# Attention window schedule: residual subtractions split into steps of their own, a staged copy of the transposed keys, and re-spaced next-batch and finish steps over the three-bank PSUM ring

A Trainium2 kernel in raw Bass, reviewed for correctness before it was run.

## The reference

~~~python
import numpy as np
import jax
import jax.numpy as jnp
def _softmax(x, axis=-1):
    return jax.nn.softmax(x, axis=axis)
def _gelu(x):
    return jax.nn.gelu(x, approximate=True)
def _silu(x):
    return jax.nn.silu(x)
def _sigmoid(x):
    return jax.nn.sigmoid(x)
def _layernorm(x, axis=-1, eps=1e-05):
    m = jnp.mean(x, axis=axis, keepdims=True)
    v = jnp.var(x, axis=axis, keepdims=True)
    return (x - m) / jnp.sqrt(v + eps)
def _scatter_add(tgt, idx, src, axis=0):
    return tgt.at[idx].add(src)
def _segment_sum(src, seg, n):
    return jax.ops.segment_sum(src, seg, n)
kernel_name = 'mk_prb_d1_jaxref_r8_a1d580'
def setup_inputs(seed: int=0):
    np.random.seed(seed)
    _w = jnp.asarray
    def _L0_attn_setup():
        import jax, jax.numpy as jnp
        import numpy as np
        N_EMBED = 256
        N_HEAD = 16
        HEAD_DIM = N_EMBED // N_HEAD
        BATCH, SEQ = (2, 256)
        def _rotate_half(t):
            d = t.shape[-1] // 2
            x1, x2 = (t[..., :d], t[..., d:])
            return jnp.concatenate([-x2, x1], axis=-1)
        key = jax.random.key(seed)
        k1, k2, k3 = jax.random.split(key, 3)
        x = jax.random.normal(k1, (BATCH, SEQ, N_EMBED), dtype=jnp.float32)
        w_attn = jax.random.normal(k2, (N_EMBED, (N_HEAD + 2) * HEAD_DIM), dtype=jnp.float32) * N_EMBED ** (-0.5)
        w_out = jax.random.normal(k3, (N_EMBED, N_EMBED), dtype=jnp.float32) * N_EMBED ** (-0.5)
        return {'x': x, 'w_attn': w_attn, 'w_out': w_out}
    _L0_attn_in = _L0_attn_setup()
    def _L0_ffn_setup():
        import jax, jax.numpy as jnp
        import numpy as np
        TOP_K = 8
        NUM_EXPERTS = 32
        key = jax.random.key(seed)
        k1, k2, k3, k4, k5 = jax.random.split(key, 5)
        B, S, D, M, E = (4, 128, 256, 96, NUM_EXPERTS)
        return {'hidden_states': jax.random.normal(k1, (B, S, D), dtype=jnp.float32), 'gate_kernel': jax.random.normal(k2, (D, E), dtype=jnp.float32) * 0.02, 'gate_proj': jax.random.normal(k3, (E, D, M), dtype=jnp.float32) * 0.02, 'up_proj': jax.random.normal(k4, (E, D, M), dtype=jnp.float32) * 0.02, 'down_proj': jax.random.normal(k5, (E, M, D), dtype=jnp.float32) * 0.02}
    _L0_ffn_in = _L0_ffn_setup()
    _d = {'L0_attn_x': _L0_attn_in['x'], 'L0_attn_w_attn': _L0_attn_in['w_attn'], 'L0_attn_w_out': _L0_attn_in['w_out'], 'L0_ffn_gate_kernel': _L0_ffn_in['gate_kernel'], 'L0_ffn_gate_proj': _L0_ffn_in['gate_proj'], 'L0_ffn_up_proj': _L0_ffn_in['up_proj'], 'L0_ffn_down_proj': _L0_ffn_in['down_proj']}
    _x0 = _d['L0_attn_x']
    _d['L0_attn_x'] = jax.random.normal(jax.random.fold_in(jax.random.key(seed), 1), (4, 512, 256), dtype=_x0.dtype)
    del _x0
    return _d
def reference(L0_attn_x, L0_attn_w_attn, L0_attn_w_out, L0_ffn_gate_kernel, L0_ffn_gate_proj, L0_ffn_up_proj, L0_ffn_down_proj):
    def _L0_attn_ref(x, w_attn, w_out):
        import jax, jax.numpy as jnp
        import numpy as np
        N_EMBED = 256
        N_HEAD = 16
        HEAD_DIM = N_EMBED // N_HEAD
        BATCH, SEQ = (2, 256)
        def _rotate_half(t):
            d = t.shape[-1] // 2
            x1, x2 = (t[..., :d], t[..., d:])
            return jnp.concatenate([-x2, x1], axis=-1)
        B, T, E = x.shape
        H, hd = (N_HEAD, HEAD_DIM)
        qkv = x @ w_attn
        q = qkv[..., :H * hd].reshape(B, T, H, hd).transpose(0, 2, 1, 3)
        k = qkv[..., H * hd:(H + 1) * hd].reshape(B, T, 1, hd).transpose(0, 2, 1, 3)
        v = qkv[..., (H + 1) * hd:].reshape(B, T, 1, hd).transpose(0, 2, 1, 3)
        pos = 10000.0 ** ((-2.0 * jnp.arange(0, hd, 2, dtype=jnp.float32) - 1.0) / hd)
        angles = jnp.arange(T, dtype=jnp.float32)[:, None] * pos[None, :]
        rot = jnp.concatenate([angles, angles], axis=-1)
        cos, sin = (jnp.cos(rot), jnp.sin(rot))
        q = q * cos + _rotate_half(q) * sin
        k = k * cos + _rotate_half(k) * sin
        scores = jnp.matmul(q, jnp.swapaxes(k, -1, -2)) * hd ** (-0.5)
        attn = jax.nn.softmax(scores, axis=-1)
        out = jnp.matmul(attn, v)
        out = out.transpose(0, 2, 1, 3).reshape(B, T, E)
        return out @ w_out
    def _L0_ffn_ref(hidden_states, gate_kernel, gate_proj, up_proj, down_proj):
        import jax, jax.numpy as jnp
        import numpy as np
        TOP_K = 8
        NUM_EXPERTS = 32
        B, S, D = hidden_states.shape
        T = B * S
        x2d = hidden_states.reshape(T, D)
        router_logits = x2d @ gate_kernel
        routing_weights = jax.nn.softmax(router_logits, axis=-1)
        routing_weights, selected_experts = jax.lax.top_k(routing_weights, TOP_K)
        routing_weights = routing_weights / jnp.sum(routing_weights, axis=-1, keepdims=True)
        flat_experts = selected_experts.reshape(-1)
        sort_idx = jnp.argsort(flat_experts)
        token_rows = sort_idx // TOP_K
        sorted_inputs = jnp.take(x2d, token_rows, axis=0)
        group_sizes = jnp.bincount(flat_experts, length=NUM_EXPERTS).astype(jnp.int32)
        w0 = jax.lax.ragged_dot(sorted_inputs, gate_proj, group_sizes, preferred_element_type=jnp.float32)
        w1 = jax.lax.ragged_dot(sorted_inputs, up_proj, group_sizes, preferred_element_type=jnp.float32)
        inter = jax.nn.silu(w0) * w1
        expert_out = jax.lax.ragged_dot(inter, down_proj, group_sizes, preferred_element_type=jnp.float32)
        unsorted = jnp.take(expert_out, jnp.argsort(sort_idx), axis=0)
        per_token = unsorted.reshape(T, TOP_K, D)
        output = jnp.einsum('BKE,BK->BE', per_token.astype(jnp.float32), routing_weights.astype(jnp.float32))
        return output.reshape(B, S, D)
    x = L0_attn_x
    xn = _layernorm(x, axis=-1)
    x = x + _L0_attn_ref(xn, L0_attn_w_attn, L0_attn_w_out) + _L0_ffn_ref(xn, L0_ffn_gate_kernel, L0_ffn_gate_proj, L0_ffn_up_proj, L0_ffn_down_proj)
    return x
_drawn_inputs = setup_inputs
def setup_inputs(seed=0):
    import zlib
    import numpy as np
    out = dict(_drawn_inputs(seed))
    spreads = {}
    factors = {'L0_ffn_gate_kernel': 8.0,
     'L0_ffn_gate_proj': 8.0,
     'L0_ffn_up_proj': 8.0,
     'L0_ffn_down_proj': 8.0,
     'L0_attn_w_out': 2.686}
    for name, (base, spread) in spreads.items():
        noise = np.random.default_rng([zlib.crc32(name.encode()), seed]).standard_normal(out[name].shape)
        drawn = base * np.exp(spread * noise) if base else spread * noise
        out[name] = jnp.asarray(drawn.astype(out[name].dtype))
    for name, factor in factors.items():
        out[name] = (out[name] * factor).astype(out[name].dtype)
    return out
~~~

## The kernel before

This version passed the check below.

Parts that the change does not touch are left out, as marked.

~~~python
from contextlib import ExitStack
import numpy as np
import concourse.bass as bass
from concourse import mybir
F32 = mybir.dt.float32
F32R = mybir.dt.float32r
BF16 = mybir.dt.bfloat16
FP16 = mybir.dt.float16
ALU = mybir.AluOpType
ACT = mybir.ActivationFunctionType
AX = mybir.AxisListType
P = 128
NB, T, D = 4, 512, 256
BLK = T // P
DC = D // P
H, HD = 16, 16
HALF = HD // 2
NQK = (H + 1) * HD
NQKV = (H + 2) * HD
E, M, TOPK = 32, 96, 8
NPROJ = NQKV + E
HID = E * M
NCH = HID // P
GE = 4
GH = GE * M
GC = GH // P
NG = E // GE
HS = 64
KS = 3 * HD
KM = KS + 2
PAIRS = H // 2
VW = 32
SCALE = HD ** -0.5
EPS = 1e-5
RINGS = 3
RING_OFF = ("norm", "xn", "rope", "split", "route", "exp", "pv", "m", "div", "next")
def prologue_steps():
    steps = ["norm", "xn", "xT0", "xT1", "proj0", "proj1", "proj2", "proj3", "rope0", "rope1", "rope2", "split0",
             "kT", "qT0", "qT1"]
    steps += [f"S0.{s}" for s in range(2 * BLK)] + ["m0", "split1", "qT2", "route0"]
    steps += [f"S1.{s}" for s in range(2 * BLK)]
    steps.insert(steps.index("S1.5"), "qmT0")
    for n in (1, 2, 3):
        steps.insert(steps.index(f"S1.{2 * n}"), f"route{n}")
    return [(0, name) for name in steps + ["wT", "next"]]
PREPARE = {(0, 1): ["norm"], (0, 5): ["xn"], (1, 3): ["xT0", "xT1"], (1, 6): ["proj0", "proj1"], (2, 3): ["proj2", "proj3"],
           (2, 5): ["rope0"], (2, 7): ["rope1"], (3, 2): ["rope2"], (3, 1): ["route0"], (3, 4): ["route1"],
           (3, 6): ["route2"], (4, 1): ["route3"], (4, 2): ["split0"], (5, 3): ["wT"], (5, 7): ["kT"],
           (6, 6): ["split1"]}
FINISH = {(1, 6): ["oT0"], (1, 7): ["oT1"], (2, 6): ["out0"], (3, 6): ["out1"]}
def window_plan(first=False, last=False):
    def pair(u):
        return u // PAIRS, u % PAIRS
    slots = []
    for u in range(PAIRS):
        (ds, ps), (dq, pq), (dm, pm), (dp, pp), (dt, pt) = (pair(u + n) for n in (2, 3, 1, -1, -2))
        at = {0: [(0, "exp0"), (0, "exp1")], 1: [(dp, f"pv{pp}.0")], 2: [(dt, f"turn{pt}")],
              3: [(0, "exp2"), (0, "exp3"), (dt, f"div{pt}")], 4: [(dm, f"qmT{pm}")], 5: [(dp, f"pv{pp}.1")], 7: [(dq, f"qT{pq}")]}
        steps = []
        for n in range(2 * BLK):
            before = at.get(n, []) if n in (0, 3) else []
            if n == 0:
                before = [(dm, f"m{pm}")] + before
            steps += before + [(ds, f"S{ps}.{n}")] + ([] if before else at.get(n, []))
            steps += [(1, name) for name in PREPARE.get((u, n), [])]
            steps += [(-1, name) for name in FINISH.get((u, n), [])]
        if u == PAIRS - 1:
            steps.append((1, "next"))
        slots.append([(ahead, name) for ahead, name in steps
                      if not (first and ahead < 0) and not (last and ahead > 0)])
    return slots
def on_ring(name):
    return not name.startswith(RING_OFF)
def ring_order(steps, banks=None):
    order, uses = {}, [0] * RINGS
    for place, step in enumerate(st for st in steps if on_ring(st[1])):
        bank = banks[step][0] if banks else place % RINGS
        order[step] = bank, uses[bank], place
        uses[bank] += 1
    return order, uses
PROLOGUE = prologue_steps()
EPILOGUE = [(-1, name) for name in "turn6 div6 pv7.0 pv7.1 turn7 div7 oT0 oT1 out0 out1".split()]
FIRST_PLAN, PLAN, LAST_PLAN = window_plan(first=True), window_plan(), window_plan(last=True)
ORDER0, USES0 = ring_order(PROLOGUE)
ORDER, USES = ring_order(sum(PLAN, []))
FIRST_ORDER, FIRST_USES = ring_order(sum(FIRST_PLAN, []), ORDER)
LAST_ORDER, LAST_USES = ring_order(sum(LAST_PLAN, []))
END_ORDER, END_USES = ring_order(EPILOGUE)
USED0 = [USES0[i] + FIRST_USES[i] - USES[i] for i in range(RINGS)]
ALL_USES = [USED0[i] + USES[i] * (NB - 1) + LAST_USES[i] + END_USES[i] for i in range(RINGS)]
def program(nc, x, w_attn, w_out, gate_kernel, gate_proj, up_proj, down_proj, cos, sin, ident, sel, out):
    down_rows = down_proj.rearrange("e m d -> (e m) d")
    xT_dram = nc.dram_tensor("xT_spill", (NB, P, 2 * DC * T), F32, kind="Internal").ap()
    acc_dram = nc.dram_tensor("acc_spill", (NB, P, BLK * D), F32, kind="Internal").ap()
    with ExitStack() as ctx:
        def sb(name, shape, dt=F32, where=ctx):
            return where.enter_context(nc.sbuf_tensor(name, shape, dt))
        def psum(name, shape):
            return ctx.enter_context(nc.psum_tensor(name, shape, F32))
        def sems(names):
            return [ctx.enter_context(nc.semaphore(name)) for name in names.split()]
# ... lines 102 to 110 left out
        wa_hi, wa_lo = (sb(n, [P, DC, NPROJ], F32R, ph1) for n in ("wa_hi", "wa_lo"))
        wo_hi, wo_lo = (sb(n, [P, DC, D], F32R, ph1) for n in ("wo_hi", "wo_lo"))
        xs = sb("xs", [P, BLK, D], where=ph1)
        xn = sb("xn", [P, BLK, D], where=ph1)
        bn = sb("bn", [P, BLK, 6], where=ph1)
        mv = sb("mv", [P, BLK, 2], where=ph1)
        veps = sb("veps", [P, BLK], where=ph1)
        rstd = sb("rstd", [P, BLK], where=ph1)
        mhalf = sb("mhalf", [P, BLK], where=ph1)
        xT = sb("xT", [P, 2, DC, T], F32R, ph1)
        qkv = sb("qkv", [P, BLK, NPROJ], where=ph1)
        rot_c = sb("rot_c", [P, BLK, NQK], where=ph1)
        rot_s = sb("rot_s", [P, BLK, NQK], where=ph1)
        qa = sb("qa", [P, BLK, H, HS], where=ph1)
        ka = sb("ka", [P, BLK, 2, HS], where=ph1)
        kT_new = sb("kT_new", [P, T], F32R, ph1)
        kT_cur = sb("kT_cur", [P, T], F32R, ph1)
        v_new = sb("v_new", [P, BLK, VW], where=ph1)
        v_cur = sb("v_cur", [P, BLK, VW], where=ph1)
        qT = sb("qT", [P, 2, T], F32R, ph1)
        qmT = sb("qmT", [P, 2, T], F32R, ph1)
        nmax = sb("nmax", [P, 2, BLK, 2], where=ph1)
        lmax = sb("lmax", [P, BLK], where=ph1)
        ex = sb("ex", [P, BLK, E], where=ph1)
        top8 = sb("top8", [P, BLK, TOPK], where=ph1)
        rest = sb("rest", [P, BLK, E], where=ph1)
        nsum = sb("nsum", [P, BLK], where=ph1)
        nrec = sb("nrec", [P, BLK], where=ph1)
        wgt = sb("wgt", [P, BLK, E], where=ph1)
        w3 = sb("w3", [P, BLK, 3 * E], BF16, ph1)
        probs = sb("probs", [P, 2, BLK, 2, T], where=ph1)
# ... lines 142 to 144 left out
        o_tok = sb("o_tok", [P, BLK, D], where=ph1)
        oT = sb("oT", [P, 2, DC, T], F32R, ph1)
        acc = sb("acc", [P, BLK, D], where=ph1)
        ph1.close()
# ... lines 149 to 151 left out
        act_g = sb("act_g", [P, 2, T])
        hid = sb("hid", [P, 2, T])
        h_hi, h_lo = sb("h_hi", [P, 2, T], F32R), sb("h_lo", [P, 2, T], F32R)
        dT = sb("dT", [P, DC, T])
        acc2 = sb("acc2", [P, BLK, D])
        ring = [psum(f"ring{i}", [P, T]) for i in range(RINGS)]
        sT = [psum(f"sT{i}", [P, 2, T]) for i in range(2)]
        pv = psum("pv", [P, T])
        gate_ps, up_ps, down_ps, wgt_ps, turn_ps = ring, (sT[0][:, 0, :], sT[0][:, 1, :]), sT[1], pv, ring[2]
        consts_in, w_in, wa_hi_done, wo_hi_done, wa_split, wo_split, fixed, identb_done = sems(
            "consts_in w_in wa_hi_done wo_hi_done wa_split wo_split fixed identb_done")
        (waited_apart,) = sems("waited_apart")
        x_in, bn_done, mv_done, veps_done, rstd_done, xn_done, xThi_done, xT_out = sems(
            "x_in bn_done mv_done veps_done rstd_done xn_done xThi_done xT_out")
        ring_full, ring_taken = (sems(" ".join(f"ring_{what}{i}" for i in range(RINGS))) for what in ("full", "taken"))
        rotc_done, rots_done, rot_done, qhi_done, qa_done, khi_done, ka_done, v_done, kT_cur_done, v_cur_done = sems(
            "rotc_done rots_done rot_done qhi_done qa_done khi_done ka_done v_done kT_cur_done v_cur_done")
        lmax_done, lsub_done, ex_done, top8_done, rest_done, nsum_done, nrec_done, selneg_done, wgt_done = sems(
            "lmax_done lsub_done ex_done top8_done rest_done nsum_done nrec_done selneg_done wgt_done")
        w3a_done, w3r_done, w3b_done, w3_done, mhi_done, m_done = sems(
            "w3a_done w3r_done w3b_done w3_done mhi_done m_done")
        (ov_done,) = sems("ov_done")
        sT_full, exp_done, pv_full, pvs_done, orec_done, norm_done, oThi_done = sems(
            "sT_full exp_done pv_full pvs_done orec_done norm_done oThi_done")
        acc_in, acc_out = sems("acc_in acc_out")
        stage_in = sems("stage_in0 stage_in1 stage_in2")
        hi_done, lo_done = sems("hi_done lo_done")
        xT2_in, acc2_in, gate_full, up_full, wps_full, silu_done, gu_done, hid_done, hhi_done, hlo_done = sems(
            "xT2_in acc2_in gate_full up_full wps_full silu_done gu_done hid_done hhi_done hlo_done")
        down_used, dT_done, turn_full, turn_taken, out_done = sems(
            "down_used dT_done turn_full turn_taken out_done")
        PRO = (ORDER0, lambda bank: 0, 0)
        def middle(b, back):
            return ORDER, lambda bank: USES[bank] * b + (USED0[bank] - USES[bank] * back), back
        def win_at(b):
# ... lines 187 to 193 left out
            return middle(b, 0), middle(b, 1)
        def ring_use(win, ahead, name):
            for order_, before, back in win:
                if (ahead + back, name) in order_:
                    bank, n, _ = order_[ahead + back, name]
                    return bank, before(bank) + n
            raise KeyError(name)
        def ring_wait(eng, which, win, ahead, names, but=None):
            latest = {}
            for name in sorted(names.split(), key=lambda name: next(
# ... lines 204 to 229 left out
        W_HILO = {"g": (g_hi, g_lo), "u": (u_hi, u_lo), "d": (d_hi, d_lo)}
# ... lines 231 to 241 left out
        def _(sp):
# ... lines 243 to 268 left out
            def spill_xT(win, j, ahead):
                ring_wait(sp, ring_taken, win, ahead, "xT0 xT1")
                sp.dma_start(row(xT_dram, j), xT[:].rearrange("p a c t -> p (a c t)").bitcast(F32)).then_inc(xT_out, 16)
            def spill_acc(i):
                ring_wait(sp, ring_taken, win_at(i + 1), -1, "out0 out1")
                sp.dma_start(row(acc_dram, i), acc[:].rearrange("p b d -> p (b d)")).then_inc(acc_out, 16)
            sp.dma_start(xs[:], tok(x, 0)).then_inc(x_in, 16)
# ... lines 276 to 330 left out
        def _(pool):
# ... lines 332 to 340 left out
            k_both = rc[:, :, H, :].unsqueeze(2).to_broadcast([P, BLK, 2, HD])
            def table(which, lo, hi):
                return cs[:, which, :, lo:hi].unsqueeze(2).to_broadcast([P, BLK, H + 1, hi - lo])
            def step(win, b, u, j, ahead, name):
                if name == "norm":
                    wait_apart(pool, mv_done, BLK * j + BLK)
                    nc.gpsimd.tensor_scalar(veps[:], mv[:, :, 1], EPS, None, ALU.add).then_inc(veps_done, 1)
                    pool.wait_ge(veps_done, j + 1)
                    pool.wait_ge(xn_done, BLK * j)
# ... lines 350 to 352 left out
                elif name == "rope0":
                    ring_wait(pool, ring_taken, win, ahead, "proj0 proj1 proj2 proj3")
                    pool.wait_ge(qhi_done, 4 * j)
                    pool.wait_ge(qa_done, 2 * j)
                    nc.gpsimd.tensor_tensor(rc, xv, table(0, 0, HD), ALU.mult).then_inc(rotc_done, 1)
                elif name == "rope1":
                    nc.gpsimd.tensor_tensor(rs[:, :, :, 0:HALF], xv[:, :, :, HALF:HD], table(1, 0, HALF),
                                            ALU.mult).then_inc(rots_done, 1)
                    nc.gpsimd.tensor_tensor(rs[:, :, :, HALF:HD], xv[:, :, :, 0:HALF], table(1, HALF, HD),
                                            ALU.mult).then_inc(rots_done, 1)
                elif name == "rope2":
                    pool.wait_ge(rotc_done, j + 1)
                    pool.wait_ge(rots_done, 2 * j + 2)
                    nc.gpsimd.tensor_tensor(rot_c[:], rot_c[:], rot_s[:], ALU.add).then_inc(rot_done, 1)
                elif name == "split0" or name == "split1":
                    half = int(name[5:])
                    if half == 0:
                        wait_apart(pool, rot_done, j + 1)
                        nc.gpsimd.tensor_copy(ka[:, :, :, 0:HD].bitcast(F32R), k_both).then_inc(khi_done, 1)
                        nc.gpsimd.tensor_copy(ka[:, :, :, 2 * HD:3 * HD].bitcast(F32R), k_both).then_inc(khi_done, 1)
                        pool.wait_ge(khi_done, 2 * j + 2)
                        nc.gpsimd.tensor_tensor(ka[:, :, :, HD:2 * HD].bitcast(F32R), k_both, ka[:, :, :, 0:HD],
                                                ALU.subtract).then_inc(ka_done, 1)
                    q, parts = rotated(half)
                    pool.wait_ge(qhi_done, 4 * j + 2 * half + 2)
                    nc.gpsimd.tensor_tensor(parts[:, :, :, 2 * HD:3 * HD].bitcast(F32R), q, parts[:, :, :, 0:HD],
                                            ALU.subtract).then_inc(qa_done, 1)
                    if half and u is None:
                        split_wo()
                elif name.startswith("m"):
# ... lines 383 to 388 left out
                    for bank, k in latest.items():
                        pool.wait_ge(ring_taken[bank], k + 1)
                    pool.sem_inc(waited_apart, 1)
                    nc.gpsimd.tensor_copy(m_hi.bitcast(F32R), nmax[:, p % 2, :, :]).then_inc(mhi_done, 1)
# ... lines 393 to 413 left out
            def split_group(n):
                raw, hi, lo = group_at(n)
                pool.wait_ge(hi_done, n + 1)
                nc.gpsimd.tensor_tensor(lo, raw, hi.bitcast(F32), ALU.subtract).then_inc(lo_done, 1)
            def split_wa():
                pool.wait_ge(wa_hi_done, 1)
# ... lines 420 to 441 left out
        def _(act):
            def take(win, ahead, name, dst, src=None):
                bank, n = ring_use(win, ahead, name)
                act.wait_ge(ring_full[bank], n + 1)
                nc.scalar.activation(dst, ring[bank][:] if src is None else src(ring[bank]), ACT.Copy
                                     ).then_inc(ring_taken[bank], 1)
            def step(win, b, u, j, ahead, name):
                if name.startswith("xT"):
# ... lines 450 to 452 left out
                    act.wait_ge(xT_out, 16 * j)
                    nc.scalar.activation(xT[:, 0, c, :], ring[bank][:], ACT.Copy).then_inc(xThi_done, 1)
                elif name.startswith("proj"):
                    k = int(name[4:])
                    if k == 0:
                        act.wait_ge(rot_done, j)
                        act.wait_ge(lsub_done, j)
                        act.wait_ge(v_done, j)
                    take(win, ahead, name, qkv[:, k, :], lambda bank: bank[:, 0:NPROJ])
                elif name == "rope0":
                    ring_wait(act, ring_taken, win, ahead, "proj0 proj1 proj2 proj3")
                    act.wait_ge(v_cur_done, j)
                    act.wait_ge(fixed, 6)
                    nc.scalar.activation(v_new[:, :, 0:HD], qkv[:, :, NQK:NQKV], ACT.Copy).then_inc(v_done, 1)
                elif name.startswith("split"):
                    half = int(name[5:])
                    q, parts = rotated(half)
                    act.wait_ge(rot_done, j + 1)
                    if ahead:
                        ring_wait(act, ring_full, win, 0, f"qmT{(half + 1) * PAIRS // 2 - 1}")
                    for k in range(2):
                        nc.scalar.activation(parts[:, :, :, k * HD:(k + 1) * HD].bitcast(F32R), q, ACT.Copy
                                             ).then_inc(qhi_done, 1)
                elif name == "route0":
                    act.wait_ge(lsub_done, j + 1)
                    nc.scalar.activation(ex[:], ex[:], ACT.Exp).then_inc(ex_done, 1)
                elif name == "kT":
                    act.wait_ge(kT_cur_done, j)
                    take(win, ahead, name, kT_new[:])
                elif name == "wT":
                    take(win, ahead, name, wT3[:, bass.ds(j * T, T)], lambda bank: bank[0:3 * E, 0:T // 2].bitcast(BF16))
                elif name.startswith("qT"):
                    take(win, ahead, name, qT[:, int(name[2:]) % 2, :])
                elif name.startswith("qmT"):
                    take(win, ahead, name, qmT[:, int(name[3:]) % 2, :])
                elif name.startswith("exp"):
                    exp(b, u, int(name[3:]))
                    if isinstance(b, int) and b == 0 and name == "exp3":
                        split_group(u)
                elif name.startswith("pv") and name.endswith(".1"):
                    p = int(name[2:-2])
                    act.wait_ge(pv_full, PAIRS * j + p + 1)
                    nc.scalar.activation(pvs[:, p % 2, :], pv[:], ACT.Copy).then_inc(pvs_done, 1)
                    if p == PAIRS - 1 and not (isinstance(b, int) and b == NB):
                        take_v(b)
                elif name == "next" and u is None:
                    take_v(0)
                elif name.startswith("oT"):
                    ring_wait(act, ring_full, win, ahead, name)
                    nc.scalar.activation(oT[:, 0, int(name[2:]), :], ring[ring_use(win, ahead, name)[0]][:], ACT.Copy
                                         ).then_inc(oThi_done, 1)
            def exp(b, u, kb):
                n = BLK * u + kb
                act.wait_ge(sT_full, BLK * PAIRS * b + n + 1)
                if kb == 0:
                    act.wait_ge(pv_full, max(u - 1, 0) if isinstance(b, int) and b == 0 else
                                PAIRS * b + u - 1)
                nc.scalar.activation(probs[:, u % 2, kb, :, :], sT[n % 2][:], ACT.Exp, scale=SCALE).then_inc(exp_done, 1)
            def take_v(b):
                if isinstance(b, int) and b == 0:
                    act.wait_ge(v_done, 1)
                nc.scalar.activation(v_cur[:], v_new[:], ACT.Copy).then_inc(v_cur_done, 1)
            def split_group(n):
                raw, hi, lo = group_at(n)
# ... lines 517 to 528 left out
            def hidden_hi(b, c):
                act.wait_ge(hid_done, NCH * b + c + 1)
                act.wait_ge(down_used, NCH * b + max(c - 1, 0))
                nc.scalar.activation(h_hi[:, c % 2, :], hid[:, c % 2, :], ACT.Copy).then_inc(hhi_done, 1)
            def experts(b, split=False):
                for c in range(NCH + 1):
                    if c < NCH:
                        silu(b, c)
                    if c:
                        hidden_hi(b, c - 1)
                        if split and (c - 1) % GC < 2 and (c - 1) // GC + 1 < NG:
                            split_group(order["ud"[(c - 1) % GC], (c - 1) // GC + 1])
                act.wait_ge(down_used, NCH * b + NCH)
# ... lines 542 to 546 left out
            split_group(order["d", 0])
            experts(0, split=True)
            with act.Fori(1, NB) as b:
                experts(b)
        @block.vector
        def _(dve):
            def step(win, b, u, j, ahead, name):
                if name == "norm":
                    dve.wait_ge(x_in, 16 * j + 16)
                    for k in range(BLK):
                        nc.vector.bn_stats(bn[:, k, :], xs[:, k, :]).then_inc(bn_done, 1)
                    dve.wait_ge(xn_done, BLK * j)
                    wait_apart(dve, bn_done, BLK * j + BLK)
                    for k in range(BLK):
                        nc.vector.bn_aggr(mv[:, k, :], bn[:, k, :]).then_inc(mv_done, 1)
                elif name == "xn":
                    dve.wait_ge(rstd_done, j + 1)
                    for k in range(BLK):
                        nc.vector.tensor_scalar(xn[:, k, :], xs[:, k, :], mv[:, k, 0:1], rstd[:, k:k + 1],
                                                ALU.subtract, ALU.mult).then_inc(xn_done, 1)
                elif name.startswith("xT"):
                    c = int(name[2:])
                    bank, n = ring_use(win, ahead, name)
                    dve.wait_ge(xThi_done, DC * j + c + 1)
                    nc.vector.tensor_tensor(xT[:, 1, c, :], ring[bank][:], xT[:, 0, c, :].bitcast(F32),
                                            ALU.subtract).then_inc(ring_taken[bank], 1)
                elif name == "route0":
                    logits = qkv[:, :, NQKV:NPROJ]
                    ring_wait(dve, ring_taken, win, ahead, "proj0 proj1 proj2 proj3")
                    dve.wait_ge(w3_done, j)
                    nc.vector.tensor_reduce(lmax[:], logits, AX.X, ALU.max).then_inc(lmax_done, 1)
                    dve.wait_ge(lmax_done, j + 1)
                    nc.vector.tensor_tensor(ex[:], logits, lmax[:].unsqueeze(2).to_broadcast([P, BLK, E]),
                                            ALU.subtract).then_inc(lsub_done, 1)
                elif name == "route1":
                    wait_apart(dve, ex_done, j + 1)
                    for k in range(BLK):
                        nc.vector.max(top8[:, k, :], ex[:, k, :]).then_inc(top8_done, 1)
                elif name == "route2":
                    wait_apart(dve, top8_done, BLK * j + BLK)
                    for k in range(BLK):
                        nc.vector.match_replace(out=rest[:, k, :], in_to_replace=top8[:, k, :], in_values=ex[:, k, :],
                                                imm_value=-1.0).then_inc(rest_done, 1)
                    nc.vector.tensor_reduce(nsum[:], top8[:], AX.X, ALU.add, negate=True).then_inc(nsum_done, 1)
                elif name == "route3":
                    dve.wait_ge(nsum_done, j + 1)
                    nc.vector.reciprocal(nrec[:], nsum[:]).then_inc(nrec_done, 1)
                    dve.wait_ge(rest_done, BLK * j + BLK)
                    nc.vector.scalar_tensor_tensor(out=wgt[:], in0=rest[:], scalar=0.0, in1=ex[:], op0=ALU.max,
                                                   op1=ALU.subtract).then_inc(selneg_done, 1)
                    dve.wait_ge(nrec_done, j + 1)
                    dve.wait_ge(selneg_done, j + 1)
                    nc.vector.tensor_tensor(wgt[:], wgt[:], nrec[:].unsqueeze(2).to_broadcast([P, BLK, E]),
                                            ALU.mult).then_inc(wgt_done, 1)
                elif name.startswith("S"):
                    p, s = map(int, name[1:].split("."))
                    bank, n = ring_use(win, ahead, name)
                    if s == 0 and not (isinstance(j, int) and PAIRS * j + p < 2):
                        dve.wait_ge(m_done, PAIRS * j + p - 1)
                    dve.wait_ge(ring_full[bank], n + 1)
                    nc.vector.tensor_reduce(nmax[:, p % 2, s // 2, s % 2:s % 2 + 1], ring[bank][:], AX.X, ALU.max,
                                            negate=True).then_inc(ring_taken[bank], 1)
                elif name.startswith("turn"):
                    p = int(name[4:])
                    bank, n = ring_use(win, ahead, name)
                    if not (isinstance(j, int) and PAIRS * j + p < 2):
                        dve.wait_ge(norm_done, PAIRS * j + p - 1)
                    dve.wait_ge(ring_full[bank], n + 1)
                    sums = ring[bank][:].rearrange("p (b k h v) -> p b h v k", b=BLK, k=2, h=2)
                    for h in range(2):
                        last = nc.vector.tensor_reduce(ov[:, p % 2, :, h, :], sums[:, :, h, 0:HD + 1, :], AX.X, ALU.add)
                        if h == 0:
                            last.then_inc(ov_done, 1)
                    last.then_inc(ring_taken[bank], 1)
                elif name.startswith("div"):
                    p = int(name[3:])
                    dve.wait_ge(ov_done, PAIRS * j + p + 1)
                    ring_wait(dve, ring_taken, win, ahead, f"turn{p}")
                    nc.vector.reciprocal(orec[:, p % 2, :, :], ov[:, p % 2, :, :, HD]).then_inc(orec_done, 1)
                elif name.startswith("oT"):
                    k, bank = int(name[2:]), ring_use(win, ahead, name)[0]
                    dve.wait_ge(oThi_done, DC * j + k + 1)
                    nc.vector.tensor_tensor(oT[:, 1, k, :], ring[bank][:], oT[:, 0, k, :].bitcast(F32),
                                            ALU.subtract).then_inc(ring_taken[bank], 1)
                elif name.startswith("out"):
                    k, bank = int(name[3:]), ring_use(win, ahead, name)[0]
                    if k == 0:
                        dve.wait_ge(acc_in, 16 * j + 16)
                    ring_wait(dve, ring_full, win, ahead, name)
                    at = slice(2 * k, 2 * k + 2)
                    nc.vector.tensor_tensor(acc[:, at, :], ring[bank][:].rearrange("p (b d) -> p b d", b=2), acc[:, at, :],
                                            ALU.add).then_inc(ring_taken[bank], 1)
                elif name == "next":
                    if u is None:
                        ring_wait(dve, ring_taken, win, ahead, "kT")
                    else:
                        dve.wait_ge(sT_full, BLK * PAIRS * j)
                    nc.vector.tensor_copy(kT_cur[:], kT_new[:].bitcast(F32)).then_inc(kT_cur_done, 1)
            windows(dve, step)
            def experts(b):
                for c in range(NCH):
                    k = NCH * b + c
                    dve.wait_ge(silu_done, k + 1)
                    dve.wait_ge(up_full, k + 1)
                    dve.wait_ge(hlo_done, NCH * b + max(c - 1, 0))
                    nc.vector.tensor_tensor(hid[:, c % 2, :], up_ps[c % 2], act_g[:, c % 2, :],
                                            ALU.mult).then_inc(gu_done, 1)
                    dve.wait_ge(gu_done, k + 1)
                    dve.wait_ge(wps_full, k + 1)
                    nc.vector.tensor_tensor(hid[:, c % 2, :], hid[:, c % 2, :], wgt_ps[:], ALU.mult).then_inc(hid_done, 1)
                dve.wait_ge(down_used, NCH * b + NCH)
                dve.wait_ge(turn_full, 2 * b)
                nc.vector.tensor_copy(dT[:, 1, :], down_ps[:, 1, :]).then_inc(dT_done, 1)
                dve.wait_ge(acc2_in, 16 * b + 16)
                for half in range(2):
                    dve.wait_ge(turn_full, 2 * b + half + 1)
                    at = slice(2 * half, 2 * half + 2)
                    nc.vector.tensor_tensor(acc2[:, at, :], acc2[:, at, :],
                                            turn_ps[:].rearrange("p (b d) -> p b d", b=2), ALU.add).then_inc(turn_taken, 1)
            experts(0)
# ... lines 667 to 669 left out
        def _(pe):
# ... lines 671 to 674 left out
            def step(win, b, u, j, ahead, name):
# ... lines 676 to 683 left out
                if not (isinstance(n, int) and n == 0):
                    pe.wait_ge(ring_taken[use], n)
                if name.startswith("xT"):
                    c = int(name[2:])
# ... lines 688 to 692 left out
                elif name.startswith("proj"):
                    k = int(name[4:])
                    if k == 0:
                        ring_wait(pe, ring_taken, win, ahead, "xT0 xT1", but=use)
                    if isinstance(j, int) and j == 0:
                        pe.wait_ge(wa_split, 1)
# ... lines 699 to 702 left out
                elif name == "kT":
                    pe.wait_ge(ka_done, j + 1)
                    for k in range(BLK):
                        mm = pe.transpose(bank[:, k * P:(k + 1) * P], ka[:, k, :, :].rearrange("p t s -> p (t s)"), identf[:])
# ... lines 707 to 711 left out
                elif name.startswith("q"):
# ... lines 713 to 716 left out
                    elif p % (PAIRS // 2) == 0:
                        pe.wait_ge(qa_done, 2 * j + 2 * p // PAIRS + 1)
                    for k in range(BLK):
                        mm = pe.transpose(bank[:, k * P:(k + 1) * P],
                                          qa[:, k, 2 * p:2 * p + 2, :].rearrange("p h s -> p (h s)"), identf[:])
                elif name.startswith("turn"):
                    p = int(name[4:])
                    pe.wait_ge(pvs_done, PAIRS * j + p + 1)
                    for k in range(BLK):
                        mm = pe.transpose(bank[:, k * P:(k + 1) * P], pvs[:, p % 2, k * P:(k + 1) * P], identf[:])
                elif name.startswith("oT"):
                    c = int(name[2:])
                    if c == 0:
                        pe.wait_ge(norm_done, PAIRS * j + PAIRS)
                    for k in range(BLK):
                        mm = pe.transpose(bank[:, k * P:(k + 1) * P], o_tok[:, k, c * P:(c + 1) * P], identf[:])
                elif name.startswith("out"):
                    half = int(name[3:])
                    if half == 0:
                        pe.wait_ge(wo_split, 1)
                        ring_wait(pe, ring_taken, win, ahead, "oT0 oT1", but=use)
                    for k in range(2):
                        at = slice((2 * half + k) * P, (2 * half + k + 1) * P)
                        for c in range(DC):
                            mm = three(bank[:, k * D:(k + 1) * D], oT[:, 0, c, at], oT[:, 1, c, at],
                                       wo_hi[:, c, :], wo_lo[:, c, :], c == 0, c == DC - 1)
                else:
                    p, s = map(int, name[1:].split("."))
                    qb, lo = s // 2, HS * (s % 2)
                    if s == 0:
                        ring_wait(pe, ring_taken, win, ahead, "kT qT0" if p == 0 else f"qT{p}", but=use)
                    mm = pe.matmul(bank[:], qT[lo:lo + KS, p % 2, qb * P:(qb + 1) * P], kT_new[lo:lo + KS, :],
                                   start=True, stop=True, tile_position=(lo, 0))
                mm.then_inc(ring_full[use], 1)
            def scores(win, b, u, kb):
                n = BLK * u + kb
                if kb == 0:
                    ring_wait(pe, ring_taken, win, 0, f"qmT{u}")
                    if u == 0:
                        pe.wait_ge(kT_cur_done, b + 1)
                if not (isinstance(b, int) and BLK * PAIRS * b + n < 2):
                    pe.wait_ge(exp_done, BLK * PAIRS * b + n - 1)
                for h in range(2):
                    lo = HS * h
                    mm = pe.matmul(sT[n % 2][:, h, :], kT_cur[lo:lo + KM, kb * P:(kb + 1) * P], qmT[lo:lo + KM, u % 2, :],
                                   start=True, stop=True, tile_position=(lo, 0))
                mm.then_inc(sT_full, 1)
            def probs_v(b, p, half):
                kbs = (2 * half, 2 * half + 1)
                if half == 0:
                    pe.wait_ge(exp_done, BLK * PAIRS * b + BLK * (p + 1))
                    if not (isinstance(b, int) and PAIRS * b + p == 0):
                        pe.wait_ge(pvs_done, PAIRS * b + p)
                    if p == 0:
                        pe.wait_ge(v_cur_done, b + 1)
                for kb in kbs:
                    for h in range(2):
# ... lines 774 to 795 left out
            for bank in range(RINGS):
                pe.wait_ge(ring_taken[bank], ALL_USES[bank])
            def experts(b):
                pe.wait_ge(xT2_in, 16 * b + 16)
# ... lines 800 to 822 left out
_INS = ["L0_attn_x", "L0_attn_w_attn", "L0_attn_w_out", "L0_ffn_gate_kernel", "L0_ffn_gate_proj", "L0_ffn_up_proj",
        "L0_ffn_down_proj"]
def _constants():
# ... lines 826 to 830 left out
    return {
# ... lines 832 to 834 left out
        "sel": np.tile(np.repeat(np.eye(E, dtype=np.float16), M, axis=1), (3, 1)),
    }
def kernel(**inputs):
# ... lines 838 to 844 left out
    for name, a in {**given, **_constants()}.items():
        arrays[f"in_{name}_dram"] = a
        args.append(nc.dram_tensor(f"in_{name}_dram", a.shape, _mybir.dt.from_np(a.dtype), kind="ExternalInput").ap())
    out = nc.dram_tensor("out_0_dram", (NB, T, D), _mybir.dt.float32, kind="ExternalOutput").ap()
# ... lines 849 to 852 left out
~~~

## The change

The window interleaves one batch's attention with preparation of the next batch and the output projection of the previous one, over three PSUM ring banks. The change gives the vector engine's residual subtractions (`lo.xT*`, `lo.oT*`) their own places after the scalar engine's high-part copies, so the vector engine need not stall on them. It moves the projection, rope, routing and finish steps to later places and moves `qT` one place earlier. The key transpose now lands in `kT_next` early, and a vector copy `kS` moves it to `kT_new` once the last scores of the current batch have been reduced.

~~~diff
--- before.py
+++ after.py
@@ -32,31 +32,32 @@
 VW = 32
 SCALE = HD ** -0.5
 EPS = 1e-5
 RINGS = 3
-RING_OFF = ("norm", "xn", "rope", "split", "route", "exp", "pv", "m", "div", "next")
+RING_OFF = ("norm", "xn", "rope", "split", "route", "exp", "pv", "m", "div", "lo",
+            "kS", "next")
 def prologue_steps():
-    steps = ["norm", "xn", "xT0", "xT1", "proj0", "proj1", "proj2", "proj3", "rope0", "rope1", "rope2", "split0",
-             "kT", "qT0", "qT1"]
+    steps = ["norm", "xn", "xT0", "lo.xT0", "xT1", "lo.xT1", "proj0", "proj1", "proj2", "proj3", "rope0", "rope1", "rope2", "split0",
+             "kT", "kS", "qT0", "qT1"]
     steps += [f"S0.{s}" for s in range(2 * BLK)] + ["m0", "split1", "qT2", "route0"]
     steps += [f"S1.{s}" for s in range(2 * BLK)]
     steps.insert(steps.index("S1.5"), "qmT0")
     for n in (1, 2, 3):
         steps.insert(steps.index(f"S1.{2 * n}"), f"route{n}")
     return [(0, name) for name in steps + ["wT", "next"]]
-PREPARE = {(0, 1): ["norm"], (0, 5): ["xn"], (1, 3): ["xT0", "xT1"], (1, 6): ["proj0", "proj1"], (2, 3): ["proj2", "proj3"],
-           (2, 5): ["rope0"], (2, 7): ["rope1"], (3, 2): ["rope2"], (3, 1): ["route0"], (3, 4): ["route1"],
-           (3, 6): ["route2"], (4, 1): ["route3"], (4, 2): ["split0"], (5, 3): ["wT"], (5, 7): ["kT"],
-           (6, 6): ["split1"]}
-FINISH = {(1, 6): ["oT0"], (1, 7): ["oT1"], (2, 6): ["out0"], (3, 6): ["out1"]}
+PREPARE = {(0, 1): ["norm"], (0, 5): ["xn"], (1, 3): ["xT0"], (1, 4): ["lo.xT0"], (1, 6): ["xT1"], (1, 7): ["lo.xT1"],
+           (2, 2): ["proj0"], (2, 4): ["proj1"], (2, 6): ["proj2"], (3, 1): ["proj3"], (3, 2): ["rope0"],
+           (3, 5): ["rope1"], (4, 1): ["rope2"], (4, 3): ["route0"], (4, 5): ["route1", "split0"], (4, 7): ["route2"],
+           (5, 1): ["kT"], (5, 2): ["route3"], (5, 7): ["kS"], (6, 3): ["wT"], (6, 6): ["split1"]}
+FINISH = {(2, 3): ["oT0"], (2, 5): ["lo.oT0"], (3, 3): ["oT1"], (3, 4): ["lo.oT1"], (4, 2): ["out0"], (4, 6): ["out1"]}
 def window_plan(first=False, last=False):
     def pair(u):
         return u // PAIRS, u % PAIRS
     slots = []
     for u in range(PAIRS):
         (ds, ps), (dq, pq), (dm, pm), (dp, pp), (dt, pt) = (pair(u + n) for n in (2, 3, 1, -1, -2))
         at = {0: [(0, "exp0"), (0, "exp1")], 1: [(dp, f"pv{pp}.0")], 2: [(dt, f"turn{pt}")],
-              3: [(0, "exp2"), (0, "exp3"), (dt, f"div{pt}")], 4: [(dm, f"qmT{pm}")], 5: [(dp, f"pv{pp}.1")], 7: [(dq, f"qT{pq}")]}
+              3: [(0, "exp2"), (0, "exp3"), (dt, f"div{pt}")], 4: [(dm, f"qmT{pm}")], 5: [(dp, f"pv{pp}.1")], 6: [(dq, f"qT{pq}")]}
         steps = []
         for n in range(2 * BLK):
             before = at.get(n, []) if n in (0, 3) else []
             if n == 0:
@@ -78,9 +79,9 @@
         order[step] = bank, uses[bank], place
         uses[bank] += 1
     return order, uses
 PROLOGUE = prologue_steps()
-EPILOGUE = [(-1, name) for name in "turn6 div6 pv7.0 pv7.1 turn7 div7 oT0 oT1 out0 out1".split()]
+EPILOGUE = [(-1, name) for name in "turn6 div6 pv7.0 pv7.1 turn7 div7 oT0 lo.oT0 oT1 lo.oT1 out0 out1".split()]
 FIRST_PLAN, PLAN, LAST_PLAN = window_plan(first=True), window_plan(), window_plan(last=True)
 ORDER0, USES0 = ring_order(PROLOGUE)
 ORDER, USES = ring_order(sum(PLAN, []))
 FIRST_ORDER, FIRST_USES = ring_order(sum(FIRST_PLAN, []), ORDER)
@@ -122,9 +123,9 @@
         rot_c = sb("rot_c", [P, BLK, NQK], where=ph1)
         rot_s = sb("rot_s", [P, BLK, NQK], where=ph1)
         qa = sb("qa", [P, BLK, H, HS], where=ph1)
         ka = sb("ka", [P, BLK, 2, HS], where=ph1)
-        kT_new = sb("kT_new", [P, T], F32R, ph1)
+        kT_next, kT_new = (sb(n, [P, T], F32R, ph1) for n in ("kT_next", "kT_new"))
         kT_cur = sb("kT_cur", [P, T], F32R, ph1)
         v_new = sb("v_new", [P, BLK, VW], where=ph1)
         v_cur = sb("v_cur", [P, BLK, VW], where=ph1)
         qT = sb("qT", [P, 2, T], F32R, ph1)
@@ -163,10 +164,10 @@
         (waited_apart,) = sems("waited_apart")
         x_in, bn_done, mv_done, veps_done, rstd_done, xn_done, xThi_done, xT_out = sems(
             "x_in bn_done mv_done veps_done rstd_done xn_done xThi_done xT_out")
         ring_full, ring_taken = (sems(" ".join(f"ring_{what}{i}" for i in range(RINGS))) for what in ("full", "taken"))
-        rotc_done, rots_done, rot_done, qhi_done, qa_done, khi_done, ka_done, v_done, kT_cur_done, v_cur_done = sems(
-            "rotc_done rots_done rot_done qhi_done qa_done khi_done ka_done v_done kT_cur_done v_cur_done")
+        rotc_done, rots_done, rot_done, qhi_done, qa_done, khi_done, ka_done, v_done, kT_new_done, kT_cur_done, v_cur_done = sems(
+            "rotc_done rots_done rot_done qhi_done qa_done khi_done ka_done v_done kT_new_done kT_cur_done v_cur_done")
         lmax_done, lsub_done, ex_done, top8_done, rest_done, nsum_done, nrec_done, selneg_done, wgt_done = sems(
             "lmax_done lsub_done ex_done top8_done rest_done nsum_done nrec_done selneg_done wgt_done")
         w3a_done, w3r_done, w3b_done, w3_done, mhi_done, m_done = sems(
             "w3a_done w3r_done w3b_done w3_done mhi_done m_done")
@@ -476,10 +477,10 @@
                 elif name == "route0":
                     act.wait_ge(lsub_done, j + 1)
                     nc.scalar.activation(ex[:], ex[:], ACT.Exp).then_inc(ex_done, 1)
                 elif name == "kT":
-                    act.wait_ge(kT_cur_done, j)
-                    take(win, ahead, name, kT_new[:])
+                    act.wait_ge(kT_new_done, j)
+                    take(win, ahead, name, kT_next[:])
                 elif name == "wT":
                     take(win, ahead, name, wT3[:, bass.ds(j * T, T)], lambda bank: bank[0:3 * E, 0:T // 2].bitcast(BF16))
                 elif name.startswith("qT"):
                     take(win, ahead, name, qT[:, int(name[2:]) % 2, :])
@@ -563,11 +564,10 @@
                     dve.wait_ge(rstd_done, j + 1)
                     for k in range(BLK):
                         nc.vector.tensor_scalar(xn[:, k, :], xs[:, k, :], mv[:, k, 0:1], rstd[:, k:k + 1],
                                                 ALU.subtract, ALU.mult).then_inc(xn_done, 1)
-                elif name.startswith("xT"):
-                    c = int(name[2:])
-                    bank, n = ring_use(win, ahead, name)
+                elif name.startswith("lo.xT"):
+                    c, bank = int(name[5:]), ring_use(win, ahead, name[3:])[0]
                     dve.wait_ge(xThi_done, DC * j + c + 1)
                     nc.vector.tensor_tensor(xT[:, 1, c, :], ring[bank][:], xT[:, 0, c, :].bitcast(F32),
                                             ALU.subtract).then_inc(ring_taken[bank], 1)
                 elif name == "route0":
@@ -622,10 +622,10 @@
                     p = int(name[3:])
                     dve.wait_ge(ov_done, PAIRS * j + p + 1)
                     ring_wait(dve, ring_taken, win, ahead, f"turn{p}")
                     nc.vector.reciprocal(orec[:, p % 2, :, :], ov[:, p % 2, :, :, HD]).then_inc(orec_done, 1)
-                elif name.startswith("oT"):
-                    k, bank = int(name[2:]), ring_use(win, ahead, name)[0]
+                elif name.startswith("lo.oT"):
+                    k, bank = int(name[5:]), ring_use(win, ahead, name[3:])[0]
                     dve.wait_ge(oThi_done, DC * j + k + 1)
                     nc.vector.tensor_tensor(oT[:, 1, k, :], ring[bank][:], oT[:, 0, k, :].bitcast(F32),
                                             ALU.subtract).then_inc(ring_taken[bank], 1)
                 elif name.startswith("out"):
@@ -635,12 +635,14 @@
                     ring_wait(dve, ring_full, win, ahead, name)
                     at = slice(2 * k, 2 * k + 2)
                     nc.vector.tensor_tensor(acc[:, at, :], ring[bank][:].rearrange("p (b d) -> p b d", b=2), acc[:, at, :],
                                             ALU.add).then_inc(ring_taken[bank], 1)
+                elif name == "kS":
+                    ring_wait(dve, ring_taken, win, ahead, "kT")
+                    nc.vector.tensor_copy(kT_new[:], kT_next[:].bitcast(F32)).then_inc(kT_new_done, 1)
                 elif name == "next":
-                    if u is None:
-                        ring_wait(dve, ring_taken, win, ahead, "kT")
-                    else:
+                    dve.wait_ge(kT_new_done, j + 1)
+                    if u is not None:
                         dve.wait_ge(sT_full, BLK * PAIRS * j)
                     nc.vector.tensor_copy(kT_cur[:], kT_new[:].bitcast(F32)).then_inc(kT_cur_done, 1)
             windows(dve, step)
             def experts(b):
@@ -743,9 +745,11 @@
                 else:
                     p, s = map(int, name[1:].split("."))
                     qb, lo = s // 2, HS * (s % 2)
                     if s == 0:
-                        ring_wait(pe, ring_taken, win, ahead, "kT qT0" if p == 0 else f"qT{p}", but=use)
+                        ring_wait(pe, ring_taken, win, ahead, f"qT{p}", but=use)
+                        if p == 0:
+                            pe.wait_ge(kT_new_done, j + 1)
                     mm = pe.matmul(bank[:], qT[lo:lo + KS, p % 2, qb * P:(qb + 1) * P], kT_new[lo:lo + KS, :],
                                    start=True, stop=True, tile_position=(lo, 0))
                 mm.then_inc(ring_full[use], 1)
             def scores(win, b, u, kb):
~~~

## The check

The check is the build for the chip, then a run in the instruction-level simulator with its race detector on. The run must end, and the outputs must be finite and agree with the reference within bounds. The ways it can end:

A. it passes
B. a data race: two accesses to the same memory (SBUF, PSUM or DRAM) that nothing orders, a PSUM bank conflict among them
C. a semaphore race: a wait that different increments can meet, or an increment or clear that is not ordered with a wait and can change what the wait sees
D. deadlock or hang: instructions wait on each other for ever, whether the build finds the cycle, the simulator stops, or the run times out
E. NaN or inf turns up in an output or on the way
F. wrong values: finite, but they differ from the reference by more than the check allows
G. a read of memory that was never written or still holds another tile's data, or an access out of bounds
H. the build refuses the kernel: no space, an operand or instruction that the hardware rules do not allow, or a check of the builder such as low-precision accumulation
I. the chip stops the program with an error

## The review, before the run

**Ring order (highest risk).** Banks are dealt as `place % RINGS` with `RINGS = 3`. The PE issues ring steps in plan order and first does `pe.wait_ge(ring_taken[use], n)`. A bank held from `X` to `lo.X` is therefore safe only if no ring step three or more places later is needed by the vector engine before `lo.X`.

- `xT0` at (1,3): next come S.4 and qmT, then `lo.xT0`. The bank's next user is S.5, after the release. Safe.
- `xT1` at (1,6): next is S.7, then `lo.xT1`. The bank's next user is S.1 of slot 2. Safe.
- `oT1` at (3,3): next come S.4 and qmT, then `lo.oT1` at (3,4). The next user is S.5. Safe.
- `oT0` at (2,3), with `lo.oT0` at (2,5), is different. Slot 0 has 11 ring steps and slot 1 has 13, so slot 2 starts at place 24.

| place | step | bank |
|---|---|---|
| 24–26 | S4.0, S4.1, S4.2 | 0, 1, 2 |
| 27, 28 | turn0, proj0 | 0, 1 |
| 29 | S4.3 | 2 |
| 30 | oT0 | 0 |
| 31 | S4.4 | 1 |
| 32 | qmT3 | 2 |
| 33 | proj1, from `(2, 4): ["proj1"]` | 0 |
| 34 | S4.5 | 1 |

`lo.oT0` follows S4.5 and pv1.1 in the plan.

The PE stops at proj1 until bank 0 is taken from oT0. The scalar engine's `oT` step only does `.then_inc(oThi_done, 1)`. The sole `ring_taken` increment for oT0 is in the vector engine's `lo.oT` branch.

The vector engine reaches S4.5 first and stops at `dve.wait_ge(ring_full[bank], n + 1)`. The PE would raise that count only after proj1. So the PE waits on `lo.oT0`, which sits behind S4.5, which waits on the PE. No other engine can break the cycle.

**When it bites.** The prologue has no `oT`. The first window drops steps with `ahead < 0`, so proj1 there waits only for turn0, which was taken long before. The middle windows (b = 1 and 2) contain both steps, so b = 1 stops at slot 2. The last window drops proj1, so S4.5 itself is the next user of oT0's bank there. In the old plan the vector engine did the `oT0` subtraction at `oT0`'s own place, so no later score could stand in front of it.

**kT_next and kT_new.**
- The scalar engine writes `kT_next` after `kT_new_done >= j`, so the previous `kS` has finished reading it.
- `kS` waits on `ring_taken` for `kT`. It stands after S7.7 at (5,7), whose reduce waited for the last PE read of `kT_new`.
- `next` waits `kT_new_done >= j + 1`, and its old `sT_full` wait remains.
- S0.0 of the next batch waits for the same count; one increment per batch matches.

**qT at n = 6.** The scalar engine's write waits on a transpose that follows all matmuls reading that half. Safe.

**split, rope, route.** `split0` at (4,5) follows qmT3 at (2,4), and `split1` at (6,6) follows qmT7 at (6,4). proj3 at (3,1) precedes rope0. route0 to route3 keep their order, and `wT` at (6,3) follows route3. `v_new` is rewritten at (3,2), after `take_v` in slot 0.

**Window seam.** There are 100 ring steps, so place 99 and the next window's place 0 share bank 0. Both are now scores, taken in order.

**Dispatch.** `lo` and `kS` are in `RING_OFF`. No shown branch of another engine matches `lo.xT0` or `kS` by prefix, and `ring_use(..., name[3:])` finds the original key.

**Space and numerics.** `kT_next` adds 2 KiB per partition. The visible phase-one buffers come to about 125 KiB, though the resident weights are not all shown. The extra copy is a plain F32R move like the existing `kT_cur` copy.

**Least trusted place:** `FINISH` `(2, 5): ["lo.oT0"]` against `PREPARE` `(2, 4): ["proj1"]`.

Chances: A 4%, B 2%, C 1%, D 89%, E 0.5%, F 1%, G 0.5%, H 1.5%, I 0.5%.

Forecast: D.

## The result

The version failed with a data race.

~~~text
RaceCondition: Single-core race (core 0)
WRITE(o_tok) without proper synchronization with prior op READ(o_tok) which is PE instruction #491, but this WRITE is only synchronized with PE instructions through #479.
Prior Instruction I-4234 :  PE Matmult wait:S[norm_done]>=R[PE_tmp_4095] out=[dt.float32@ring0_set:[[512, 128], [1, 128]]] in=[dt.float32@identf_set:[[128, 128], [1, 128]], dt.float32@o_tok_set:[[1024, 128], [1, 128]]] start_tensor_calc=True stop_tensor_calc=True is_transpose=True tile_size=(128, 128) tile_position=(0, 0) 
Current Instruction I-486 :  PL TensorTensor wait:S[orec_done]>=R[Pool_tmp_483] out=[dt.float32@o_tok_set:[[1024, 128], [256, 4], [1, 32]]] in=[dt.float32@ov_set:[[272, 128], [17, 8], [1, 16]], dt.float32@orec_set:[[16, 128], [1, 8], [0, 16]]] op=AluOpType.mult  update:S[norm_done]++1
~~~

## The repair

A later version passed the same check. Against the failing version:

~~~diff
--- before.py
+++ after.py
@@ -38,23 +38,23 @@
 def prologue_steps():
     steps = ["norm", "xn", "xT0", "lo.xT0", "xT1", "lo.xT1", "proj0", "proj1", "proj2", "proj3", "rope0", "rope1", "rope2", "split0",
              "kT", "kS", "qT0", "qT1"]
     steps += [f"S0.{s}" for s in range(2 * BLK)] + ["m0", "split1", "qT2", "route0"]
     steps += [f"S1.{s}" for s in range(2 * BLK)]
     steps.insert(steps.index("S1.5"), "qmT0")
     for n in (1, 2, 3):
         steps.insert(steps.index(f"S1.{2 * n}"), f"route{n}")
     return [(0, name) for name in steps + ["wT", "next"]]
-PREPARE = {(0, 1): ["norm"], (0, 5): ["xn"], (1, 3): ["xT0"], (1, 4): ["lo.xT0"], (1, 6): ["xT1"], (1, 7): ["lo.xT1"],
-           (2, 2): ["proj0"], (2, 4): ["proj1"], (2, 6): ["proj2"], (3, 1): ["proj3"], (3, 2): ["rope0"],
+PREPARE = {(0, 1): ["norm"], (0, 5): ["xn"], (0, 7): ["xT0"], (1, 1): ["lo.xT0"], (1, 3): ["xT1"], (1, 4): ["lo.xT1"],
+           (2, 2): ["proj0"], (2, 5): ["proj1"], (2, 7): ["proj2"], (3, 1): ["proj3"], (3, 2): ["rope0"],
            (3, 5): ["rope1"], (4, 1): ["rope2"], (4, 3): ["route0"], (4, 5): ["route1", "split0"], (4, 7): ["route2"],
            (5, 1): ["kT"], (5, 2): ["route3"], (5, 7): ["kS"], (6, 3): ["wT"], (6, 6): ["split1"]}
-FINISH = {(2, 3): ["oT0"], (2, 5): ["lo.oT0"], (3, 3): ["oT1"], (3, 4): ["lo.oT1"], (4, 2): ["out0"], (4, 6): ["out1"]}
+FINISH = {(1, 6): ["oT0"], (1, 7): ["lo.oT0"], (2, 3): ["oT1"], (2, 4): ["lo.oT1"], (3, 3): ["out0"], (3, 6): ["out1"]}
 def window_plan(first=False, last=False):
     def pair(u):
         return u // PAIRS, u % PAIRS
     slots = []
     for u in range(PAIRS):
         (ds, ps), (dq, pq), (dm, pm), (dp, pp), (dt, pt) = (pair(u + n) for n in (2, 3, 1, -1, -2))
         at = {0: [(0, "exp0"), (0, "exp1")], 1: [(dp, f"pv{pp}.0")], 2: [(dt, f"turn{pt}")],
               3: [(0, "exp2"), (0, "exp3"), (dt, f"div{pt}")], 4: [(dm, f"qmT{pm}")], 5: [(dp, f"pv{pp}.1")], 6: [(dq, f"qT{pq}")]}
         steps = []
~~~

## Why

**The fault is the new place of `oT0`.** `FINISH` now holds `(2, 3): ["oT0"]`. It was at `(1, 6)` before.

`oT0` transposes the previous batch's attention output with `o_tok[:, k, c * P:(c + 1) * P]`. For c = 0 that is columns 0–127, which hold pairs 0–3. `o_tok` is one buffer, `[P, BLK, D]`, so the next batch's pairs land in the same columns.

The Pool's `div` branch is among the lines left out, but by the message those writes are its part of the `div` steps. In `window_plan`, slot u has `pt` from `pair(u - 2)`, and `at[3]` contains `div{pt}`. Slot 2 therefore holds `div0` of the current batch. For n = 3 the `at` entries come before the score, so slot 2 runs turn0, proj0, exp2, exp3, div0, S4.3, oT0. The overwrite of columns 0–31 stands before the read of the old values.

**How the message arises.** The vector engine's `div0` waits for turn0 to be taken, then increments `orec_done`. The Pool's multiply waits on `orec_done` and writes `o_tok`. This chain reaches back to the PE's turn0 and no further. `oT0` comes later in PE order, so nothing orders the write against its reads.

The reported read is `oT0`:
- only the c = 0 branch waits on `norm_done`;
- the output is `ring0`, and `oT0` is place 30, bank 0.

The numbers fit as well. If #479 is turn0's last transpose, then six proj0 matmuls, four score matmuls for exp2 and exp3, and one for S4.3 put `oT0`'s first transpose at #491. That count numbers matmuls and transposes alone, and assumes three matmuls per `three` call and that the PE issues the scores under the `exp` steps; the last two rest on lines left out.

The PE's wait, `pe.wait_ge(norm_done, PAIRS * j + PAIRS)`, says only that the old batch is complete. It cannot hold back a later write.

In the old plan `oT0` and `oT1` at (1,6) and (1,7) preceded turn0 at (2,2) in PE order. Any `div0` write was thus already behind them through the same chain. No printed line names that protection; it came from the schedule alone, since the same waits did not order the moved read.

`oT1` at (3,3) was safe in this respect. It reads columns 128–255, which the current batch first overwrites at div4 in slot 6.

**The repair.** The `FINISH` line is the cure: `(1, 6): ["oT0"]` puts the reads before turn0 again, so turn0 → `ov_done` → `orec_done` → Pool write orders them. `(2, 3): ["oT1"]` still precedes div4. This orders the accesses properly and does not merely quiet the check. The `out0` and `out1` moves follow `oT`.

The `PREPARE` moves of `xT0`, `xT1`, their `lo` steps, `proj1` and `proj2` do not touch `o_tok`. They re-space the ring. Whether `FINISH` alone would pass is not run.

**What the run does not settle.** By the printed code the review's cycle also exists: the PE at proj1 (place 33) waits for `lo.oT0`, which stands behind S4.5 (place 34) on the vector engine. The race stopped the run, so that hang is not run. The same `FINISH` line removes it: `oT0` becomes place 23 on bank 2, whose next user is place 26, after `lo.oT0` at (1,7).

## On a chip

It would do harm on a chip. The Trainium skill's page "Trainium Architecture — The Big Picture" says engines are independent and unsynchronised access to the same memory is a real hazard. By the code, a Pool write that lands first puts the new batch's pair 0 into the previous batch's output; the hang at proj1 would follow by the code alone, not run.

## The review in hindsight

The review forecast D and gave B 2%. It stopped on the right step, "`oT0` at (2,3), with `lo.oT0` at (2,5), is different.", but treated the move as a ring-bank question only. It never asked whether the operand of the moved step still held the old batch. `o_tok` and `norm_done` appear nowhere in it.

The Pool's own `div` lines were left out, so its write and its waits had to be inferred, but the lines that pointed to the fault were in view: `(dt, f"div{pt}")` in `at[3]`, the rule that n = 3 puts those entries before the score, the single buffer `o_tok = sb("o_tok", [P, BLK, D], where=ph1)`, and the PE's read of its columns. Its own table lists turn0 at place 27 and oT0 at place 30. Asking what turn0 releases leads to `orec_done` and the overwrite.

The cycle it described holds by the printed code, with waiter and holder placed correctly. It sits at place 33, though, while the unordered read is at place 30, so it was not the first failure. Having found this cycle, the review went on to other steps without checking the buffer that `oT0` reads.

## What to carry to other kernels

When a step moves in a software-pipelined schedule, check each buffer it reads for the next overwrite as well as the bank it takes. A single buffer reused per batch may be protected only by the old order of steps on one engine. A wait that says the producer has finished (`norm_done` here) does not stop the next batch's producer; follow the writer's own waits back and see whether they reach past the reader. After finding one fault, check whether an earlier step in the same schedule fails first.
